# Graph attention layer: projection, normalisation, edge softmax, segment aggregation and residual

A Trainium2 kernel in raw Bass, and a series of changes to it. Each change is traced through the code, then its result is given.

The kernel first walks all chunks of `U` rows per partition, gathering source rows of `x`, projecting them into `src_rows` and `src_score`, and storing a normalised residual result for every node. A second pass gathers destination rows, forms edge scores from `attr`, carries a running maximum and running sums along the edges, and scatters finished rows over `out`. Pool issues the indirect gathers and scatters through an eight-slot ring, `gathered`, with index columns held in `row_idx` and `scatter_idx` and staged into `idx_now` and `out_idx_now`. The sync engine moves nodes, edge attributes and stored rows, while PE, ACT and DVE transpose, project, take roots and combine. Counting semaphores such as `rows_gathered`, `turned`, `attr_in`, `final_done` and `rows_scattered` order the engines.

## The inputs

The reference program's inputs, by name, type and shape:

~~~text
x: float32 [100000, 64]
src: int32 [50000]
dst: int32 [50000]
edge_attr_16: float32 [50000, 16]
L0_gnn_W_node: float32 [64, 64]
L0_gnn_W_edge: float32 [16, 4]
L0_gnn_attn_src: float32 [4, 16]
L0_gnn_attn_dst: float32 [4, 16]
L0_gnn_ln_gamma: float32 [64]
L0_gnn_ln_beta: float32 [64]
~~~

## The kernel

This version passes the check below. Parts that the changes do not touch are left out, as marked.

~~~python
import concourse.bass as bass
from concourse import mybir
from contextlib import ExitStack
OWN_STEP = 6 + 4 * 3
OWN_CHUNK = 21
class Steps:
    def __init__(self, engine, sem):
        self.engine, self.sem, self.base, self.n = engine, sem, 0, 0
    def enter(self, step, first, per_step):
        self.before, self.per_step = self.base + self.n, per_step
        self.base, self.n = per_step * step + (self.before - per_step * first), 0
    def leave(self, turns):
        assert self.n == self.per_step, (self.n, self.per_step)
        self.base, self.n = self.before + self.per_step * turns, 0
    def link(self, instruction):
        instruction.then_inc(self.sem, 1)
        self.n += 1
        self.engine.wait_ge(self.sem, self.base + self.n)
def wait(engine, sem, value):
    if not (isinstance(value, int) and value <= 0):
        engine.wait_ge(sem, value)
class Unit:
    def __init__(self, u, kind, idx, turn, slot, ring, half=0):
        self.u, self.kind, self.idx, self.turn = u, kind, idx, turn
        self.slot, self.ring, self.half = slot, ring, half
def gnn_layer_kernel(nc, x, src, dst, edge_attr, w_node, w_edge, attn_src, attn_dst, gamma, beta, out):
    f32, i32 = mybir.dt.float32, mybir.dt.int32
    ALU, ACT, AX = mybir.AluOpType, mybir.ActivationFunctionType, mybir.AxisListType
    P = 128
    N, F = x.shape
    E, ED = edge_attr.shape
    H = w_edge.shape[1]
    HD = F // H
    EPS_LN, EPS_SOFTMAX, NEG_SLOPE = 1e-5, 1e-8, 0.2
    U = 14
    EDGES = -(-E // (P * U)) * U
    CHUNKS = EDGES // U
    LAST_E = E - (P - 1) * EDGES
    ROWS = N // P // 2 * 2
    DC = 2 * U
    REST = ROWS - (CHUNKS - 1) * DC
    TAIL = N - P * ROWS
    PT = TAIL // 2
    assert CHUNKS % 2 == 0 and 0 < LAST_E <= EDGES and U < REST and REST + 2 <= DC and TAIL % 2 == 0
    UNITS = 3 * CHUNKS
    SLOTS = 8
    SRC_TURNS, OFF = divmod(CHUNKS, SLOTS)
    FULL_A = LAST_E // U
    assert SLOTS % 2 == 0 and OFF * 2 == SLOTS and FULL_A % 2 == 1 and LAST_E % U
    STEPS = CHUNKS // 2
    ROWS_A = 112
    NONE = float(1 << 20)
    G = F + H
    BANK = 512
    UH = U // 2
    SQUARES = BANK + UH * G
    assert U * F <= SQUARES and SQUARES + U <= 2 * BANK and UH * G <= BANK and UH % 2 == 1
    ctx = ExitStack()
    with ctx:
        def sb(name, shape, dt=f32):
            return ctx.enter_context(nc.sbuf_tensor(name, shape, dt))
        def sem(name):
            return ctx.enter_context(nc.semaphore(name))
        src_rows = sb("src_rows", [P, EDGES, F])
        src_score = sb("src_score", [P, EDGES, H])
        row_idx = sb("row_idx", [P, 2 * EDGES], i32)
        dst_int = sb("dst_int", [P, EDGES + 2], i32)
        dst_f = sb("dst_f", [P, EDGES + 2])
        continues = sb("continues", [P, EDGES])
        head = sb("head", [P, EDGES + 1])
        head_end = sb("head_end", [P, EDGES])
        scatter_idx = sb("scatter_idx", [P, EDGES], i32)
        flag = dst_int[:, 0:EDGES].bitcast(f32)
        fix_idx = sb("fix_idx", [P, 1], i32)
# ... lines 75 to 89 left out
        wedge_b = sb("wedge_b", [P, ED, H])
        idx_now = sb("idx_now", [P, SLOTS, U], i32)
        out_idx_now = sb("out_idx_now", [P, SLOTS, U], i32)
        gathered = sb("gathered", [P, SLOTS, U, F])
        attr = sb("attr", [P, 2, U, ED])
# ... lines 95 to 122 left out
        R = G * (U + 1)
# ... lines 124 to 126 left out
        psT = ctx.enter_context(nc.psum_tensor("psT", [P, 1024], f32))
        psC = ctx.enter_context(nc.psum_tensor("psC", [P, 1024], f32))
        psH = [ctx.enter_context(nc.psum_tensor(f"psH{r}", [P, 1024], f32)) for r in range(2)]
# ... lines 130 to 178 left out
        PER_GATHER = 16 * U
        def unit1(s, i):
            if isinstance(s, int) and 6 * s + i >= UNITS:
                return unit2(0, 6 * s + i - UNITS)
            it, k = divmod(i, 3)
            return Unit(s * 6 + i, "node" if k else "src", s * 2 + it, s + it // 2, it % 2, i % 2, max(k - 1, 0))
        def unit2(s, j):
            return Unit(s * 2 + (UNITS + j), "dst", s * 2 + j, s + j // 2, j % 2, j % 2)
# ... lines 187 to 196 left out
        def gathered_rows(u):
            return gathered[:, bass.ds((u.idx + CHUNKS) % SLOTS, 1)].rearrange("p s k f -> p (s k) f")
        def ends_ps(n):
            return psT[0:G, n * P:(n + 1) * P] if n < 4 else psT[0:G, 512:512 + P]
        @block.sync
        def _(sp):
            def edge_parts(tile, dram, done):
                full = dram[0:(P - 1) * EDGES].rearrange("(p k) -> p k", p=P - 1)
                sp.dma_start(tile[0:ROWS_A], full[0:ROWS_A]).then_inc(done, 16)
                sp.dma_start(tile[ROWS_A:P - 1], full[ROWS_A:P - 1]).then_inc(done, 16)
                sp.dma_start(tile[P - 1:P, 0:LAST_E], dram[(P - 1) * EDGES:E].unsqueeze(0)).then_inc(done, 16)
            def load_attr(u, last_rows):
                to = attr[:, u.slot].rearrange("p k d -> p (k d)")
                cols = bass.ds(u.idx * (U * ED), U * ED)
                sp.dma_start(to[0:ROWS_A], attr_main[0:ROWS_A, cols]).then_inc(attr_in[u.slot], 16)
                sp.dma_start(to[ROWS_A:P - 1], attr_main[ROWS_A:P - 1, cols]).then_inc(attr_in[u.slot], 16)
                if last_rows:
                    sp.dma_start(to[P - 1:P, 0:last_rows * ED],
                                 attr_last[bass.ds(u.idx * (U * ED), last_rows * ED)].unsqueeze(0))\
                        .then_inc(attr_in[u.slot], 16)
                else:
                    sp.sem_inc(attr_in[u.slot], 16)
            def load_nodes(u):
                to = (2 * u.slot + u.half) * (U * F)
                sp.dma_start(nodes[:, to:to + U * F], x_main[:, bass.ds(u.idx * (DC * F) + u.half * (U * F), U * F)])\
                    .then_inc(nodes_in[u.slot][u.half], 16)
            sp.wait_ge(pads_set, 2)
            edge_parts(row_idx[:, 0:EDGES], src, src_in)
            for i in (1, 2, 4, 5):
                load_nodes(unit1(0, i))
            sp.dma_start(w_two[0:F, :], w_node).then_inc(weights_in, 16)
            sp.dma_start(w_two[F:P, :], w_node).then_inc(weights_in, 16)
            for n, a in enumerate((attn_src, attn_dst)):
                sp.dma_start(attn_b[:, n, :], a.rearrange("h d -> (h d)").partition_broadcast(P)).then_inc(weights_in, 16)
            sp.dma_start(gamma_b[:, :], gamma.partition_broadcast(P)).then_inc(weights_in, 16)
            sp.dma_start(beta_b[:, :], beta.partition_broadcast(P)).then_inc(weights_in, 16)
            sp.dma_start(wedge_b[:, :, :].rearrange("p d h -> p (d h)"),
                         w_edge.rearrange("d h -> (d h)").partition_broadcast(P)).then_inc(weights_in, 16)
            for j in range(2):
                load_attr(unit2(0, j), U)
            edge_parts(dst_int[:, 1:EDGES + 1], dst, dst_in)
            for to, at in ((dst_int[1:P, 0:1], EDGES - 1), (dst_int[0:P - 1, EDGES + 1:EDGES + 2], EDGES)):
                step = dst[at:at + (P - 2) * EDGES + 1:EDGES]
                sp.dma_start(to, step.unsqueeze(1), allow_slow_non_contiguous=True).then_inc(dst_in, 16)
            def store(u):
                sp.wait_ge(rows_done, u.idx * 2 + (u.half + 1))
                sp.dma_start(out_main[:, bass.ds(u.idx * (DC * F) + u.half * (U * F), U * F)],
                             done_rows[:, u.half].rearrange("p j f -> p (j f)")).then_inc(rows_stored[u.half], 16)
            with sp.Fori(0, STEPS - 2) as s:
                for i in (1, 2, 4, 5):
                    store(unit1(s, i))
                    load_nodes(unit1(s, i + 6))
            for t in range(CHUNKS - 4, CHUNKS - 1):
                for i in (1, 2):
                    store(unit1(0, 3 * t + i))
                    if t + 2 < CHUNKS - 1:
                        load_nodes(unit1(0, 3 * (t + 2) + i))
                    elif t + 2 == CHUNKS - 1:
                        base, at = DC * F, (CHUNKS - 1) * DC * F
                        if i == 1:
                            sp.dma_start(nodes[:, base:base + U * F], x_main[:, at:at + U * F]).then_inc(nodes_in[1][0], 16)
                            continue
                        sp.dma_start(nodes[:, base + U * F:base + REST * F], x_main[:, at + U * F:ROWS * F])\
                            .then_inc(nodes_in[1][1], 16)
                        sp.dma_start(nodes[0:PT, base + REST * F:base + (REST + 2) * F], x_tail).then_inc(nodes_in[1][1], 16)
            at, left = (CHUNKS - 1) * DC * F, REST - U
            store(unit1(0, UNITS - 2))
            sp.wait_ge(rows_done, 2 * CHUNKS)
            sp.dma_start(out_main[:, at + U * F:ROWS * F],
                         done_rows[:, 1, 0:left, :].rearrange("p j f -> p (j f)")).then_inc(rows_stored[1], 16)
            sp.dma_start(out_tail, done_rows[0:PT, 1, left:left + 2, :].rearrange("p j f -> p (j f)"))\
                .then_inc(rows_stored[1], 16)
            for half in range(2):
                sp.wait_ge(rows_stored[half], 16 * (CHUNKS + half))
            def next_attr(s, last_rows):
                for j in range(2):
                    u = unit2(s, j)
                    sp.wait_ge(args_ready, u.idx - 1)
                    load_attr(u, last_rows[j])
            with sp.Fori(1, FULL_A // 2) as s:
                next_attr(s, (U, U))
            next_attr(FULL_A // 2, (U, LAST_E % U))
            with sp.Fori(FULL_A // 2 + 1, STEPS) as s:
                next_attr(s, (0, 0))
        @block.gpsimd
        def _(pool):
            def group(transfer, meanwhile, at):
                for k in range(U):
                    if k == at:
                        meanwhile()
                    transfer(k)
            def gather(slot, meanwhile, place=None, at=4):
                place = slot if place is None else place
                group(lambda k: nc.gpsimd.indirect_dma_start(
                    out=gathered[:, slot, k, :], out_offset=None, in_=x[:, :],
                    in_offset=bass.IndirectOffsetOnAxis(ap=idx_now[:, place, k:k + 1], axis=0),
                    bounds_check=N - 1, oob_is_err=False).then_inc(rows_gathered[slot], 16), meanwhile, at)
            def scatter(slot, place, meanwhile):
                group(lambda k: nc.gpsimd.indirect_dma_start(
                    out=out[:, :],
                    out_offset=bass.IndirectOffsetOnAxis(ap=out_idx_now[:, place, k:k + 1], axis=0),
                    in_=gathered[:, slot, k, :], in_offset=None,
                    bounds_check=N - 1, oob_is_err=False).then_inc(rows_scattered[slot], 16), meanwhile, 4)
            def report(turn, slot):
                pool.wait_ge(rows_gathered[slot], (turn + 1) * PER_GATHER)
                pool.sem_inc(units_gathered, 1)
            def stage(now, indices, unit, first, end):
                nc.gpsimd.tensor_copy(now[:, first:end, :].rearrange("p s k -> p (s k)"),
                                      indices[:, bass.ds(unit * U, (end - first) * U)]).then_inc(idx_staged, 1)
                pool.wait_ge(idx_staged, 1)
                pool.sem_clear(idx_staged)
            pool.wait_ge(src_in, 48)
            stage(idx_now, row_idx, 0, 0, SLOTS)
            gather(0, lambda: None)
            nc.gpsimd.memset(ident[:, :], 0.0).then_inc(pool_const, 1)
            pool.wait_ge(pool_const, 1)
            nc.gpsimd.affine_select(out=ident[:, :], in_=ident[:, :], compare_op=ALU.not_equal, fill=1.0, base=0,
                                    pattern=[[-1, P]], channel_multiplier=1).then_inc(pool_const, 1)
            for slot in range(1, SLOTS - 1):
                gather(slot, lambda: report(0, slot - 1))
            pool.wait_ge(flags_ready, 1)
            def before_turn(turn):
                pool.wait_ge(turned, 3 * SLOTS * (turn - 1) + 1)
                report(turn - 1, SLOTS - 2)
                stage(idx_now, row_idx, turn * SLOTS, 0, SLOTS - 1)
            def within_turn(turn, slot):
                pool.wait_ge(turned, 3 * SLOTS * (turn - 1) + (3 * slot + 4))
                if slot == 0:
                    report(turn - 1, SLOTS - 1)
                    stage(idx_now, row_idx, turn * SLOTS + (SLOTS - 1), SLOTS - 1, SLOTS)
                else:
                    report(turn, slot - 1)
            gather(SLOTS - 1, lambda: before_turn(1))
            with pool.Fori(1, SRC_TURNS + 1) as turn:
                for slot in range(SLOTS - 1):
                    gather(slot, lambda: within_turn(turn, slot))
                gather(SLOTS - 1, lambda: before_turn(turn + 1))
            for slot in range(OFF - 1):
                gather(slot, lambda: within_turn(SRC_TURNS + 1, slot))
            gather(OFF - 1, lambda: report(SRC_TURNS + 1, OFF - 2))
            stage(out_idx_now, scatter_idx, 0, SLOTS - 1, SLOTS)
            stage(out_idx_now, scatter_idx, 1, 0, SLOTS - 1)
            for half in range(2):
                pool.wait_ge(rows_stored[half], 16 * (CHUNKS + half))
            pool.wait_ge(final_done, 1)
            scatter(OFF, SLOTS - 1, lambda: None)
            def next_finished(chunk):
                pool.wait_ge(final_done, chunk + 1)
                pool.sem_inc(scatters_begun, 1)
            def while_scattering(turn, place, places):
                pool.wait_ge(rows_scattered[(OFF + place) % SLOTS], (turn + 1) * PER_GATHER)
                before = CHUNKS + SLOTS + place - 1
                report(turn + before // SLOTS, before % SLOTS)
                if place == 0:
                    stage(idx_now, row_idx, turn * SLOTS + (CHUNKS + SLOTS), 0, places)
            def while_gathering(turn, place, places):
                if place == 0:
                    stage(out_idx_now, scatter_idx, turn * SLOTS + SLOTS, SLOTS - 1, SLOTS)
                if place == SLOTS - 1:
                    stage(out_idx_now, scatter_idx, turn * SLOTS + (SLOTS + 1), 0, SLOTS - 1)
                elif place < places - 1:
                    next_finished(turn * SLOTS + (place + 2))
            def scatters_and_gathers(turn, places):
                next_finished(turn * SLOTS + 1)
                for place in range(places):
                    scatter((OFF + place + 1) % SLOTS, place, lambda: while_scattering(turn, place, places))
                    gather((OFF + place) % SLOTS, lambda: while_gathering(turn, place, places), place, U - 1)
            turns, left = divmod(CHUNKS - SLOTS, SLOTS)
            with pool.Fori(0, turns) as turn:
                scatters_and_gathers(turn, SLOTS)
            scatters_and_gathers(turns, left)
            for c in range(CHUNKS - SLOTS + 1, CHUNKS):
                def meanwhile():
                    if c == CHUNKS - SLOTS + 1:
                        report(2 * CHUNKS // SLOTS - 1, SLOTS - 1)
                        first = (turns + 1) * SLOTS + 1
                        stage(out_idx_now, scatter_idx, first, 0, CHUNKS - first)
                pool.wait_ge(final_done, c + 1)
                scatter((OFF + c) % SLOTS, (c - 1) % SLOTS, meanwhile)
            pool.wait_ge(fix_done, 1)
            nc.gpsimd.indirect_dma_start(
                out=out[:, :], out_offset=bass.IndirectOffsetOnAxis(ap=fix_idx[:, 0:1], axis=0),
                in_=fix_row[:, :], in_offset=None, bounds_check=N - 1, oob_is_err=False).then_inc(fix_scattered, 16)
            for slot in range(SLOTS):
                pool.wait_ge(rows_scattered[slot], (CHUNKS + slot) // SLOTS * PER_GATHER)
            pool.wait_ge(fix_scattered, 16)
        @block.tensor
        def _(pe):
            def turn(u, slot):
                if u.kind != "node":
                    pe.wait_ge(units_gathered, u.idx + (1 if u.kind == "src" else CHUNKS + 1))
                else:
                    last = isinstance(u.idx, int) and u.u == UNITS - 1
                    pe.wait_ge(nodes_in[u.slot][u.half], 16 * (u.turn + 1 + last))
                pe.wait_ge(turned_copied, u.u)
                if u.kind != "node":
                    rows = gathered[:, slot]
                else:
                    rows = nodes_v[:, u.slot, u.half * U:(u.half + 1) * U, :]
                for m in range(U // 2):
                    last = nc.tensor.transpose(psT[:, m * P:(m + 1) * P],
                                               rows[:, 2 * m:2 * m + 2, :].rearrange("p j f -> p (j f)"), ident[:, :])
                last.then_inc(turned, 1)
            def take_mean(u):
                pe.wait_ge(turned_copied, u.u + 1)
                pe.wait_ge(relu_ready, u.u)
                for a in range(0, U * F, 512):
                    b = min(a + 512, U * F)
                    last = nc.tensor.matmul(psC[:, a:b], center[:, :], xT[:, u.ring, a:b], start=True, stop=True)
                last.then_inc(centered, 1)
            def project(u):
                pe.wait_ge(relu_ready, u.u + 1)
                pe.wait_ge(h_free, u.u + 1)
                ps = psH[u.ring]
                def edge_rows(m, first, end):
                    at = 2 * m + first
                    col = at * G if at < UH else BANK + (at - UH) * G
                    w = w_pair_edge[:, int(u.kind == "dst"), first:end].rearrange("p r g -> p (r g)")
                    nc.tensor.matmul(ps[:, col:col + (end - first) * G], relu[:, u.ring, m * P:(m + 1) * P], w,
                                     start=True, stop=True)
                for m in range(U // 2):
# ... lines 418 to 420 left out
                    elif 2 * m + 1 == UH:
                        edge_rows(m, 0, 1)
                        edge_rows(m, 1, 2)
                    else:
                        edge_rows(m, 0, 2)
                    last = nc.tensor.matmul(ps[:, SQUARES + 2 * m:SQUARES + 2 * (m + 1)],
# ... lines 427 to 431 left out
            turn(unit1(0, 0), 0)
            turn(unit1(0, 1), None)
            pe.wait_ge(const_ready, 1)
            take_mean(unit1(0, 0))
            with pe.Fori(0, SRC_TURNS) as t:
                for i in range(3 * SLOTS):
                    turn(unit1(t * (SLOTS // 2), i + 2), (i + 2) // 3 % SLOTS)
                    take_mean(unit1(t * (SLOTS // 2), i + 1))
                    project(unit1(t * (SLOTS // 2), i))
            for i in range(3 * OFF):
                s = SRC_TURNS * (SLOTS // 2)
                if i + 2 < 3 * OFF:
                    turn(unit1(s, i + 2), (i + 2) // 3)
                if i + 1 < 3 * OFF:
                    take_mean(unit1(s, i + 1))
                project(unit1(s, i))
            def chunk(u, slot):
                turn(u, slot)
                take_mean(u)
                project(u)
            for j in range(OFF):
                chunk(unit2(0, j), OFF + j)
            with pe.Fori(0, SRC_TURNS) as t:
                for j in range(SLOTS):
                    chunk(unit2(t * (SLOTS // 2) + OFF // 2, j), j)
            pe.wait_ge(ends_ready, 1)
            for n in range(5):
# ... lines 459 to 463 left out
        def _(act):
            def copy_turned(u):
                act.wait_ge(turned, u.u + 1)
                nc.scalar.copy(xT[:, u.ring, :], psT[:, 0:U * F]).then_inc(turned_copied, 1)
            def square_and_relu(u):
                act.wait_ge(centered, u.u + 1)
                nc.scalar.square(squares[:, u.ring, :], psC[:, 0:U * F])
                nc.scalar.activation(relu[:, u.ring, :], psC[:, 0:U * F], ACT.Relu).then_inc(relu_ready, 1)
            def square_h(u):
                act.wait_ge(h_ready, u.u + 1)
                if u.kind == "node":
                    nc.scalar.square(work[:, u.ring, :], psH[u.ring][:, 0:U * F]).then_inc(h_squared, 1)
            def root(u):
                act.wait_ge(var_ready, u.u + 1)
                nc.scalar.sqrt(std[:, u.ring, :], var[:, u.ring, :]).then_inc(std_ready, 1)
            def step(s, i):
                root(unit1(s, i - 2))
                copy_turned(unit1(s, i + 1))
                square_and_relu(unit1(s, i))
                square_h(unit1(s, i - 1))
# ... lines 484 to 488 left out
            square_h(unit1(0, 0))
            with act.Fori(0, STEPS - 1) as s:
                for i in range(2, 8):
                    step(s, i)
            for i in range(2, 5):
                step(STEPS - 1, i)
            root(unit1(STEPS - 1, 3))
            square_and_relu(unit1(STEPS - 1, 5))
            square_h(unit1(STEPS - 1, 4))
            root(unit1(STEPS - 1, 4))
            square_h(unit1(STEPS - 1, 5))
            root(unit1(STEPS - 1, 5))
            def chunk(u, ahead):
                root(u)
# ... lines 503 to 517 left out
            square_and_relu(unit2(0, 0))
            with act.Fori(0, STEPS - 1) as s:
                for j in range(2):
                    chunk(unit2(s, j), unit2(s, j + 1))
            chunk(unit2(STEPS - 1, 0), unit2(STEPS - 1, 1))
            chunk(unit2(STEPS - 1, 1), None)
            act.wait_ge(ends_turned, 1)
            nc.scalar.copy(ends_t[:, 0:4, :].rearrange("p n q -> p (n q)"), psT[0:G, 0:512])
# ... lines 526 to 533 left out
        def _(dve):
            V = nc.vector
            own = Steps(dve, dve_steps)
            link = own.link
            V.memset(row_idx[96:P, 0:EDGES], 0).then_inc(pads_set, 1)
            V.memset(dst_int[:, :], int(NONE)).then_inc(pads_set, 1)
            V.memset(center[:, :], 0.0)
# ... lines 541 to 550 left out
            link(V.tensor_reduce(w_row[:, 0:1], w_two[:, :], AX.X, ALU.add))
            V.tensor_scalar(w_row[:, 1:2], w_row[:, 0:1], 1.0 / F, None, ALU.mult)
            for n in range(2):
                V.tensor_tensor(attn_w[:, n, :], w_two[:, :], attn_b[:, n, :], ALU.mult)
            link(V.memset(w_row[:, 2:3], 0.0))
            for r in range(2):
                lo = r * F
                V.tensor_scalar(w_pair_centered[lo:lo + F, lo:lo + F], w_two[lo:lo + F, :],
                                w_row[lo:lo + F, 1:2], None, ALU.subtract)
                for n in range(2):
                    V.tensor_copy(w_pair_edge[lo:lo + F, n, r, 0:F], w_two[lo:lo + F, :])
# ... lines 562 to 573 left out
            V.tensor_tensor(continues[:, :], here, prev, ALU.is_equal)
            V.tensor_scalar(head[:, 0:EDGES], here, dst_f[:, 0:1], None, ALU.is_equal)
            V.tensor_scalar(row_idx[:, EDGES:2 * EDGES], here, float(N - 1), None, ALU.min)
            link(V.tensor_tensor(flag, here, nxt, ALU.not_equal))
            V.memset(continues[:, 0:1], 0.0)
# ... lines 579 to 581 left out
            link(V.scalar_tensor_tensor(flag, here, NONE, flag, ALU.subtract, ALU.mult))
            V.tensor_scalar(scatter_idx[:, :], flag, NONE, None, ALU.add)
            link(V.tensor_tensor(fix_f[:, 0:1], here[:, EDGES - 1:EDGES], nxt[:, EDGES - 1:EDGES], ALU.is_equal))
            link(V.tensor_tensor(fix_f[:, 1:2], fix_f[:, 0:1], head[:, EDGES - 1:EDGES], ALU.mult))
            link(V.tensor_tensor(fix_f[:, 2:3], head[:, 0:1], fix_f[:, 1:2], ALU.is_gt))
            link(V.scalar_tensor_tensor(fix_f[:, 3:4], here[:, 0:1], NONE, fix_f[:, 2:3], ALU.subtract, ALU.mult))
            V.tensor_scalar(fix_idx[:, :], fix_f[:, 3:4], NONE, None, ALU.add).then_inc(flags_ready, 1)
            def variances(u):
                dve.wait_ge(h_ready, u.u + 1)
                sq = psH[u.ring][:, SQUARES:SQUARES + U]
                if u.kind != "node":
                    V.tensor_scalar(var[:, u.ring, :], sq, 1.0 / F, EPS_LN, ALU.mult, ALU.add).then_inc(var_ready, 1)
                    return
                dve.wait_ge(h_squared, u.idx * 2 + (u.half + 1))
                V.tensor_scalar(part[:, 0, :], sq, EPS_LN / F, EPS_LN * EPS_LN, ALU.mult, ALU.add)
                link(V.tensor_reduce(part[:, 1, :], work[:, u.ring, :].rearrange("p (j f) -> p j f", f=F), AX.X, ALU.add))
                V.scalar_tensor_tensor(var[:, u.ring, :], part[:, 1, :], 1.0 / F, part[:, 0, :],
                                       ALU.mult, ALU.add).then_inc(var_ready, 1)
            def wide(ap, n=F):
                return ap.unsqueeze(2).broadcast_to([P, U, n])
            def every(ap):
                return ap.unsqueeze(1).broadcast_to([P, U, F])
            def edges_of(u):
                return psH[u.ring][:, :].rearrange("p (b c) -> p b c", b=2)[:, :, 0:UH * G]\
                    .rearrange("p b (j g) -> p b j g", g=G)
            def halves(ap):
                return ap.rearrange("p (b j) f -> p b j f", b=2)
            def wide_halves(ap, n):
                return ap.rearrange("p (b j) -> p b j", b=2).unsqueeze(3).broadcast_to([P, 2, UH, n])
            def scale(u):
                dve.wait_ge(std_ready, u.u + 1)
                link(V.reciprocal(rstd[:, u.ring, :], std[:, u.ring, :]))
                if u.kind == "src":
                    at = bass.ds(u.idx * U, U)
                    V.tensor_tensor(halves(src_score[:, at, :]), edges_of(u)[:, :, :, F:G],
                                    wide_halves(rstd[:, u.ring, :], H), ALU.mult)
                    V.tensor_tensor(halves(src_rows[:, at, :]), edges_of(u)[:, :, :, 0:F],
                                    wide_halves(rstd[:, u.ring, :], F), ALU.mult).then_inc(h_free, 1)
                    return
# ... lines 621 to 623 left out
            def add_residual(u):
                if u.kind == "src":
                    return
                y = done_rows[:, u.half]
                x_rows = nodes_v[:, u.slot, u.half * U:(u.half + 1) * U, :]
                dve.wait_ge(h_free, u.u + 3)
                link(V.tensor_tensor(y, y, every(gamma_b[:, :]), ALU.mult))
                link(V.tensor_tensor(y, y, every(beta_b[:, :]), ALU.add))
                V.tensor_tensor(y, y, x_rows, ALU.add).then_inc(rows_done, 1)
            def step(s, i):
                variances(unit1(s, i))
                add_residual(unit1(s, i - 1))
                scale(unit1(s, i))
            variances(unit1(0, 0))
            scale(unit1(0, 0))
            for i in range(1, 7):
                step(0, i)
            with dve.Fori(1, STEPS - 1) as s:
                own.enter(s, 1, OWN_STEP)
                for i in range(1, 7):
                    step(s, i)
                own.leave(STEPS - 2)
            for i in range(1, 6):
                step(STEPS - 1, i)
            add_residual(unit1(STEPS - 1, 5))
            dve.wait_ge(rows_done, 2 * CHUNKS)
            link(V.memset(sums[:, :, U:U + 1], 0.0))
            def heads(ap):
                return ap.unsqueeze(2).broadcast_to([P, H, HD, U])
            def output(u, n):
                y = done_rows[:, u.slot, :, :]
                agg = work[:, 0, :].rearrange("p (j f) -> p j f", f=F)
                if isinstance(u.idx, int) and u.idx < 2:
                    dve.wait_ge(rows_stored[u.slot], 16 * (CHUNKS + u.slot))
                if isinstance(u.idx, int) and u.idx == 0:
                    V.tensor_copy(first_x[:, :], gathered[:, OFF, 0, :])
                    V.tensor_scalar(first_h[:, :], edges_of(u)[:, 0, 0, 0:F], rstd[:, 0, 0:1], None, ALU.mult)
                V.tensor_tensor(halves(y), edges_of(u)[:, :, :, 0:F], wide_halves(rstd[:, 0, :], F),
                                ALU.mult).then_inc(h_free, 1)
                dve.wait_ge(h_free, u.u + 3)
                link(V.tensor_tensor(y, y, agg, ALU.add))
                link(V.tensor_reduce(mean[:, :], y, AX.X, ALU.add))
                link(V.tensor_scalar(mean[:, :], mean[:, :], 1.0 / F, None, ALU.mult))
                V.tensor_tensor(y, y, wide(mean[:, :]), ALU.subtract).then_inc(y_centered, 1)
                dve.wait_ge(y_squared, n)
# ... lines 669 to 676 left out
            def chunk(u):
                at = bass.ds(u.idx * U, U)
                V.tensor_copy(score[:, :, 0:1], peak[:, :, U:U + 1])
                V.tensor_copy(terms[:, :, 0:1], sums[:, :, U:U + 1])
                V.tensor_copy(cont4[:, :, 1:U + 1], continues[:, at].unsqueeze(1).broadcast_to([P, H, U]))
                tmp = work[:, 1, :].rearrange("p (k h d) -> p k h d", h=H, d=ED)
                dve.wait_ge(attr_in[u.slot], 48 * (u.turn + 1))
# ... lines 684 to 686 left out
                link(V.tensor_reduce(escore[:, :, :].rearrange("p h k -> p k h"), tmp, AX.X, ALU.add))
                V.tensor_tensor(raw[:, :, :], src_score[:, at, :].rearrange("p k h -> p h k"), escore[:, :, :], ALU.add)
                variances(u)
                dve.wait_ge(std_ready, u.u + 1)
# ... lines 691 to 700 left out
                link(V.tensor_tensor(args[:, 1], peak[:, :, 0:U], peak[:, :, 1:U + 1], ALU.subtract))
                V.tensor_scalar(args[:, 1], args[:, 1], 0.0, None, ALU.min).then_inc(args_ready, 1)
                dve.wait_ge(exps_ready, u.idx + 1)
                V.tensor_tensor(decay4[:, :, 1:U + 1], exps[:, 1], cont4[:, :, 1:U + 1], ALU.mult).then_inc(decay_ready, 1)
                V.tensor_copy(terms[:, F:G, 1:U + 1], exps[:, 0])
                for h in range(H):
                    last = V.tensor_tensor(terms[:, h * HD:(h + 1) * HD, 1:U + 1],
                                           src_rows[:, at, h * HD:(h + 1) * HD].rearrange("p k d -> p d k"),
                                           exps[:, 0, h, :].unsqueeze(1).broadcast_to([P, HD, U]), ALU.mult)
                link(last)
# ... lines 711 to 713 left out
                V.tensor_tensor(decay[:, :, 0:U], sums[:, :, 1:U + 1],
                                head_end[:, at].unsqueeze(1).broadcast_to([P, G, U]), ALU.mult)
                V.tensor_tensor(peak_t[:, :, :], peak[:, :, 1:U + 1],
                                head_end[:, at].unsqueeze(1).broadcast_to([P, H, U]), ALU.mult)
                link(V.tensor_scalar(inv[:, :, :], sums[:, F:G, 1:U + 1], EPS_SOFTMAX, None, ALU.add))
                V.tensor_reduce(head_add[:, 0:G], decay[:, :, 0:U], AX.X, ALU.add)
                V.tensor_reduce(head_add[:, G:G + H], peak_t[:, :, :], AX.X, ALU.add)
# ... lines 721 to 729 left out
            for j in range(2):
                chunk(unit2(0, j))
            with dve.Fori(1, STEPS) as s:
                own.enter(s, 1, 2 * OWN_CHUNK)
                for j in range(2):
# ... lines 735 to 750 left out
            link(V.tensor_tensor(line[:, 3, 0:P], last_peak, line[:, 0, 1:P + 1], ALU.subtract))
            V.tensor_scalar(line[:, 2:4, 0:P], line[:, 2:4, 0:P], 0.0, None, ALU.min).then_inc(fix_args, 1)
            dve.wait_ge(fix_exps, 1)
            V.tensor_tensor(line[:, 6, 0:P], line[:, 4, 0:P], whole, ALU.mult)
# ... lines 755 to 781 left out
_INS = ['x', 'src', 'dst', 'edge_attr_16', 'L0_gnn_W_node', 'L0_gnn_W_edge', 'L0_gnn_attn_src',
        'L0_gnn_attn_dst', 'L0_gnn_ln_gamma', 'L0_gnn_ln_beta']
def kernel(**inputs):
# ... lines 785 to 790 left out
    for name in _INS:
        a = _np.ascontiguousarray(inputs[name])
        arrays[f"in_{name}_dram"] = a
        args.append(nc.dram_tensor(f"in_{name}_dram", a.shape, _mybir.dt.from_np(a.dtype), kind="ExternalInput").ap())
    out = nc.dram_tensor("out_0_dram", inputs["x"].shape, _mybir.dt.float32, kind="ExternalOutput").ap()
# ... lines 796 to 799 left out
~~~

## The check

Each version is built for the chip and then run in the instruction-level simulator with its race detector on. The run must end, and the outputs must be finite and agree with the reference within bounds. A version can fail by a data race (a PSUM bank conflict among them), a semaphore race, a deadlock, NaN or inf, wrong values, a read of memory that it has not written, or a refusal by the build. The simulator fills memory that was never written with NaN and refuses most reads of bytes that still belong to an earlier tile.

## Change 1, to the kernel above

~~~diff
--- before.py
+++ after.py
@@ -285,16 +285,16 @@
                     if k == at:
                         meanwhile()
                     transfer(k)
-            def gather(slot, meanwhile, place=None, at=4):
-                place = slot if place is None else place
+            def gather(slot, meanwhile, index=None, at=4):
+                index = idx_now[:, slot, :] if index is None else index
                 group(lambda k: nc.gpsimd.indirect_dma_start(
                     out=gathered[:, slot, k, :], out_offset=None, in_=x[:, :],
-                    in_offset=bass.IndirectOffsetOnAxis(ap=idx_now[:, place, k:k + 1], axis=0),
+                    in_offset=bass.IndirectOffsetOnAxis(ap=index[:, k:k + 1], axis=0),
                     bounds_check=N - 1, oob_is_err=False).then_inc(rows_gathered[slot], 16), meanwhile, at)
-            def scatter(slot, place, meanwhile):
+            def scatter(slot, index, meanwhile):
                 group(lambda k: nc.gpsimd.indirect_dma_start(
                     out=out[:, :],
-                    out_offset=bass.IndirectOffsetOnAxis(ap=out_idx_now[:, place, k:k + 1], axis=0),
+                    out_offset=bass.IndirectOffsetOnAxis(ap=index[:, k:k + 1], axis=0),
                     in_=gathered[:, slot, k, :], in_offset=None,
                     bounds_check=N - 1, oob_is_err=False).then_inc(rows_scattered[slot], 16), meanwhile, 4)
             def report(turn, slot):
@@ -306,14 +306,13 @@
                 pool.wait_ge(idx_staged, 1)
                 pool.sem_clear(idx_staged)
             pool.wait_ge(src_in, 48)
-            stage(idx_now, row_idx, 0, 0, SLOTS)
-            gather(0, lambda: None)
+            gather(0, lambda: None, row_idx[:, 0:U])
             nc.gpsimd.memset(ident[:, :], 0.0).then_inc(pool_const, 1)
             pool.wait_ge(pool_const, 1)
             nc.gpsimd.affine_select(out=ident[:, :], in_=ident[:, :], compare_op=ALU.not_equal, fill=1.0, base=0,
                                     pattern=[[-1, P]], channel_multiplier=1).then_inc(pool_const, 1)
             for slot in range(1, SLOTS - 1):
-                gather(slot, lambda: report(0, slot - 1))
+                gather(slot, lambda: report(0, slot - 1), row_idx[:, slot * U:(slot + 1) * U])
             pool.wait_ge(flags_ready, 1)
             def before_turn(turn):
                 pool.wait_ge(turned, 3 * SLOTS * (turn - 1) + 1)
@@ -326,7 +325,7 @@
                     stage(idx_now, row_idx, turn * SLOTS + (SLOTS - 1), SLOTS - 1, SLOTS)
                 else:
                     report(turn, slot - 1)
-            gather(SLOTS - 1, lambda: before_turn(1))
+            gather(SLOTS - 1, lambda: before_turn(1), row_idx[:, (SLOTS - 1) * U:SLOTS * U])
             with pool.Fori(1, SRC_TURNS + 1) as turn:
                 for slot in range(SLOTS - 1):
                     gather(slot, lambda: within_turn(turn, slot))
@@ -334,12 +333,11 @@
             for slot in range(OFF - 1):
                 gather(slot, lambda: within_turn(SRC_TURNS + 1, slot))
             gather(OFF - 1, lambda: report(SRC_TURNS + 1, OFF - 2))
-            stage(out_idx_now, scatter_idx, 0, SLOTS - 1, SLOTS)
             stage(out_idx_now, scatter_idx, 1, 0, SLOTS - 1)
             for half in range(2):
                 pool.wait_ge(rows_stored[half], 16 * (CHUNKS + half))
             pool.wait_ge(final_done, 1)
-            scatter(OFF, SLOTS - 1, lambda: None)
+            scatter(OFF, scatter_idx[:, 0:U], lambda: None)
             def next_finished(chunk):
                 pool.wait_ge(final_done, chunk + 1)
                 pool.sem_inc(scatters_begun, 1)
@@ -350,7 +348,7 @@
                 if place == 0:
                     stage(idx_now, row_idx, turn * SLOTS + (CHUNKS + SLOTS), 0, places)
             def while_gathering(turn, place, places):
-                if place == 0:
+                if place == 0 and places == SLOTS:
                     stage(out_idx_now, scatter_idx, turn * SLOTS + SLOTS, SLOTS - 1, SLOTS)
                 if place == SLOTS - 1:
                     stage(out_idx_now, scatter_idx, turn * SLOTS + (SLOTS + 1), 0, SLOTS - 1)
@@ -359,8 +357,10 @@
             def scatters_and_gathers(turn, places):
                 next_finished(turn * SLOTS + 1)
                 for place in range(places):
-                    scatter((OFF + place + 1) % SLOTS, place, lambda: while_scattering(turn, place, places))
-                    gather((OFF + place) % SLOTS, lambda: while_gathering(turn, place, places), place, U - 1)
+                    scatter((OFF + place + 1) % SLOTS, out_idx_now[:, place, :],
+                            lambda: while_scattering(turn, place, places))
+                    gather((OFF + place) % SLOTS, lambda: while_gathering(turn, place, places),
+                           idx_now[:, place, :], U - 1)
             turns, left = divmod(CHUNKS - SLOTS, SLOTS)
             with pool.Fori(0, turns) as turn:
                 scatters_and_gathers(turn, SLOTS)
@@ -369,10 +369,8 @@
                 def meanwhile():
                     if c == CHUNKS - SLOTS + 1:
                         report(2 * CHUNKS // SLOTS - 1, SLOTS - 1)
-                        first = (turns + 1) * SLOTS + 1
-                        stage(out_idx_now, scatter_idx, first, 0, CHUNKS - first)
                 pool.wait_ge(final_done, c + 1)
-                scatter((OFF + c) % SLOTS, (c - 1) % SLOTS, meanwhile)
+                scatter((OFF + c) % SLOTS, scatter_idx[:, c * U:(c + 1) * U], meanwhile)
             pool.wait_ge(fix_done, 1)
             nc.gpsimd.indirect_dma_start(
                 out=out[:, :], out_offset=bass.IndirectOffsetOnAxis(ap=fix_idx[:, 0:1], axis=0),
~~~

The first turn's gathers and the scatters of the first and last chunks now take their indices straight from `row_idx` and `scatter_idx`, and the matching `stage` calls go. Two things are to be checked: whether every place of `idx_now` and `out_idx_now` still read is staged first with the right chunk, and whether each slice of `row_idx` or `scatter_idx` read directly is complete and not being written.

The eight first-turn gathers read `row_idx` by slot, so `idx_now` has its first reader in turn 1. `before_turn(1)` puts units 8 to 14 into places 0 to 6, and `within_turn(1, 0)` puts unit 15 into place 7; later turns of the first pass repeat this, `while_scattering` stages the second pass's places at place 0 before their gathers, and each `stage` waits on `idx_staged`. The asserts make `OFF` 4, so `turns` is `SRC_TURNS - 1` and `left` is 4. Place p of `out_idx_now` serves chunk 8 * turn + p + 1: places 0 to 6 are staged from chunk 1 onward, and place 7 at place 0 of each full turn. The partial turn reads places 0 to 3 only, and the closing loop reads `scatter_idx`. Every place still read is staged first.

`pool.wait_ge(src_in, 48)` counts the three loads of `row_idx[:, 0:EDGES]`, which follow the pad memset through `pads_set`. DVE's `ALU.min` result goes to columns from `EDGES` on, so it misses these slices. DVE, a strict FIFO, writes `scatter_idx` ahead of the instruction that raises `flags_ready`, with linked instructions between, and Pool waits for that before any scatter. Both slices are complete.

Verdict: it passes the check.

Result: the version passed the check.

## Change 2, on top of change 1

~~~diff
--- before.py
+++ after.py
@@ -306,7 +306,8 @@
                 pool.wait_ge(idx_staged, 1)
                 pool.sem_clear(idx_staged)
             pool.wait_ge(src_in, 48)
-            gather(0, lambda: None, row_idx[:, 0:U])
+            stage(idx_now, row_idx, 0, 0, SLOTS)
+            gather(0, lambda: None)
             nc.gpsimd.memset(ident[:, :], 0.0).then_inc(pool_const, 1)
             pool.wait_ge(pool_const, 1)
             nc.gpsimd.affine_select(out=ident[:, :], in_=ident[:, :], compare_op=ALU.not_equal, fill=1.0, base=0,
~~~

The staging of the first `SLOTS` units into `idx_now` returns, and the gather of slot 0 reads its indices there, while slots 1 to `SLOTS - 1` still read `row_idx`. Two things are to be checked: whether `idx_now` slot 0 is written before `gather(0, ...)` reads it, and whether `before_turn(1)` overwrites `idx_now` only after that gather has finished.

`stage(idx_now, row_idx, 0, 0, SLOTS)` copies 8 * 14 = 112 columns of `row_idx` into all eight places. It runs behind `pool.wait_ge(src_in, 48)`, which counts the three 16-step loads of the source indices. The copy raises `idx_staged` on completion, and Pool waits for 1 and clears it before `gather(0, lambda: None)` issues its first transfer. Place 0 therefore holds unit 0 when it is read. The clear also means that the wait in the following `stage` pairs with its own copy.

Gather 0 adds 16 to `rows_gathered[0]` for each of 14 transfers, 224 in all, which is `PER_GATHER`. During `gather(1, ...)`, `report(0, 0)` waits for 1 * `PER_GATHER`, so all 14 transfers have landed, and their indices have been read, before Pool goes on. `before_turn(1)` comes later in Pool's program, inside the gather of slot 7, and only then copies units 8 to 14 over places 0 to 6. The gathers of slots 1 to 7 take their indices from `row_idx`, so that overwrite meets no pending reader.

Verdict: it passes the check.

Result: the version passed the check.

## Change 3, on top of change 1

~~~diff
--- before.py
+++ after.py
@@ -242,10 +242,17 @@
                 sp.wait_ge(rows_done, u.idx * 2 + (u.half + 1))
                 sp.dma_start(out_main[:, bass.ds(u.idx * (DC * F) + u.half * (U * F), U * F)],
                              done_rows[:, u.half].rearrange("p j f -> p (j f)")).then_inc(rows_stored[u.half], 16)
-            with sp.Fori(0, STEPS - 2) as s:
-                for i in (1, 2, 4, 5):
-                    store(unit1(s, i))
-                    load_nodes(unit1(s, i + 6))
+            def turn_over(s, last_rows):
+                for k in range(2):
+                    for i in (3 * k + 1, 3 * k + 2):
+                        store(unit1(s, i))
+                        load_nodes(unit1(s, i + 6))
+                    load_attr(unit1(s, 3 * k + 6), last_rows[k])
+            with sp.Fori(0, FULL_A // 2 - 1) as s:
+                turn_over(s, (U, U))
+            turn_over(FULL_A // 2 - 1, (U, LAST_E % U))
+            with sp.Fori(FULL_A // 2, STEPS - 2) as s:
+                turn_over(s, (0, 0))
             for t in range(CHUNKS - 4, CHUNKS - 1):
                 for i in (1, 2):
                     store(unit1(0, 3 * t + i))
@@ -259,6 +266,8 @@
                         sp.dma_start(nodes[:, base + U * F:base + REST * F], x_main[:, at + U * F:ROWS * F])\
                             .then_inc(nodes_in[1][1], 16)
                         sp.dma_start(nodes[0:PT, base + REST * F:base + (REST + 2) * F], x_tail).then_inc(nodes_in[1][1], 16)
+                if t + 2 < CHUNKS:
+                    load_attr(unit1(0, 3 * (t + 2)), 0)
             at, left = (CHUNKS - 1) * DC * F, REST - U
             store(unit1(0, UNITS - 2))
             sp.wait_ge(rows_done, 2 * CHUNKS)
~~~

The sync engine now also calls `load_attr` for later chunks during the first pass, between the row stores and node loads. Two things are to be checked: whether `attr[:, u.slot]` still holds a chunk's own edge attributes when `chunk(u)` reads it, and whether `attr_in[u.slot]` reaching `48 * (u.turn + 1)` means that chunk's load has landed.

Before its loops the sync engine calls `load_attr(unit2(0, j), U)`, which puts chunk 0 into `attr[:, 0]`. `unit1(s, 6)` is chunk 2s + 2 in that same slot, and `turn_over` loads it with no wait on `args_ready`. The first pass thus writes chunks 2, 4 and so on up to `CHUNKS - 2` over chunk 0, which the second pass has yet to use. Slot 0 no longer holds chunk 0's attributes.

Each call adds 48 to `attr_in[u.slot]`, so the first pass alone brings `attr_in[0]` to `48 * STEPS`, at least 288 for any `SRC_TURNS` of 1 or more, as `STEPS` is `4 * SRC_TURNS + 2`. In the second pass `next_attr` loads chunk 2 into `attr[:, 0]` once `args_ready` is 1. DVE's `chunk(unit2(1, 0))` waits for 48 * 2 = 96, a count reached long before. It can therefore read `attr[:, 0]` while the DMA into rows `0:ROWS_A` is still writing.

Read and write are unordered, a data race. Chunk 0's wrong attributes would show only when outputs are compared, after the detector has stopped the run.

Verdict: it fails with a data race.

Result: the version failed with a data race.

~~~text
RaceCondition: Single-core race (core 0)
READ(attr) without proper synchronization with prior op WRITE(attr) that updates attr_in0 to 688, but this READ only waited on attr_in0 >= 16. The prior op is SDMA packets on HWDGE queue of SP (qSPDynamicHW) engines 0,1,2,3,4,5,6,7,8,9,10,11,12,13,14,15 (#201 on engine 0).
Prior Instruction I-334 :  SP DMACopy out=[dt.float32@attr_set:[[448, 112], [1, 224]], R64[SP_bcreg0_lo:SP_bcreg0_hi]] in=[dt.float32@in_edge_attr_16_dram_set:R[SP_tmp_332][[6272, 112], [1, 224]], R64[SP_bcreg0_lo:SP_bcreg0_hi]] queue=qSPDynamicHW mode=Copy oob_is_err=True cce_op=AluOpType.bypass single_packet=False ant_dge_precooked=True  update:S[attr_in0]+=16
[cut]
~~~

## Change 4, on top of change 1

~~~diff
--- before.py
+++ after.py
@@ -312,7 +312,7 @@
             nc.gpsimd.affine_select(out=ident[:, :], in_=ident[:, :], compare_op=ALU.not_equal, fill=1.0, base=0,
                                     pattern=[[-1, P]], channel_multiplier=1).then_inc(pool_const, 1)
             for slot in range(1, SLOTS - 1):
-                gather(slot, lambda: report(0, slot - 1), row_idx[:, slot * U:(slot + 1) * U])
+                gather(slot, lambda: report(0, slot - 1))
             pool.wait_ge(flags_ready, 1)
             def before_turn(turn):
                 pool.wait_ge(turned, 3 * SLOTS * (turn - 1) + 1)
~~~

The first-turn gathers of slots 1 to `SLOTS - 2` go back to the default index, `idx_now[:, slot, :]`, while slots 0 and `SLOTS - 1` still read `row_idx`. Two things are to be checked: whether `before_turn(1)` restages `idx_now` only after those gathers have finished, and whether `idx_now` slots 1 to `SLOTS - 2` hold the first turn's indices when they start.

Each gather of slots 1 to 6 calls `report(0, slot - 1)` at k = 4, which waits for `PER_GATHER`, 224, on the slot before. `before_turn(1)` then calls `report(0, SLOTS - 2)` for slot 6 ahead of its `stage`. All seven earlier gathers have landed when places 0 to 6 are copied, so the restaging comes after those readers.

In the version it starts from, no `stage` call precedes the first gather: `gather(0, ...)` reads `row_idx[:, 0:U]` and Pool goes straight to `ident`. The earliest `stage` into `idx_now` sits in `before_turn(1)`, which runs inside the gather of slot 7. With `index=None`, `gather(1, ...)` takes `idx_now[:, 1, :]`. Its transfers k = 0 to 3 are issued even before its own `meanwhile`, and k = 0 reads `idx_now[:, 1, 0:1]`.

That column has never been written when the transfer uses it as row numbers. Slots 2 to 6 would do the same, but slot 1 is issued first, so the read of unwritten `idx_now` stops the run there.

Verdict: it reads memory that it has not written, or goes out of bounds.

Result: the version read memory that it had not written, or went out of bounds.

~~~text
RuntimeError: Attempt to read data for sbuf tensor idx_now (id: 32) accessed memory that's uninitialized
~~~

## Change 5, to the kernel above

~~~diff
--- before.py
+++ after.py
@@ -334,7 +334,6 @@
             for slot in range(OFF - 1):
                 gather(slot, lambda: within_turn(SRC_TURNS + 1, slot))
             gather(OFF - 1, lambda: report(SRC_TURNS + 1, OFF - 2))
-            stage(out_idx_now, scatter_idx, 0, SLOTS - 1, SLOTS)
             stage(out_idx_now, scatter_idx, 1, 0, SLOTS - 1)
             for half in range(2):
                 pool.wait_ge(rows_stored[half], 16 * (CHUNKS + half))
~~~

The `stage` call that copies the first chunk of `scatter_idx` into place `SLOTS - 1` of `out_idx_now` is removed before the scatters begin. Two things are to be checked: whether place `SLOTS - 1` of `out_idx_now` holds the first chunk's indices when `scatter(OFF, SLOTS - 1, ...)` reads it, and whether the remaining `stage` call still pairs its `idx_staged` increment, wait and clear.

`scatter(OFF, SLOTS - 1, lambda: None)` takes its destinations from `out_idx_now[:, place, k:k + 1]` with place 7. Ahead of it in Pool's program the only `stage` left for that buffer is `stage(out_idx_now, scatter_idx, 1, 0, SLOTS - 1)`, whose range 0 to 7, end excluded, fills places 0 to 6 with chunks 1 to 7. Place 7 gets its first copy in `while_gathering` at place 0, which belongs to `scatters_and_gathers` and comes after this scatter. The waits between, on `rows_stored` and `final_done`, order the rows and write no indices. At k = 0 the transfer therefore reads `out_idx_now[:, 7, 0:1]` with no writer before it.

The remaining `stage` raises `idx_staged` once, waits for 1 and clears it, so its pairing is intact and Pool does reach the scatter.

The first scatter reads index memory that was never written, and the run is refused there. Without that refusal, whatever bits lay in that place would serve as row numbers of `out`.

Verdict: it reads memory that it has not written, or goes out of bounds.

Result: the version read memory that it had not written, or went out of bounds.

~~~text
RuntimeError: Attempt to read data for sbuf tensor out_idx_now (id: 33) accessed memory that's uninitialized
~~~

## Change 6, to the kernel above

~~~diff
--- before.py
+++ after.py
@@ -350,7 +350,7 @@
                 if place == 0:
                     stage(idx_now, row_idx, turn * SLOTS + (CHUNKS + SLOTS), 0, places)
             def while_gathering(turn, place, places):
-                if place == 0:
+                if place == 0 and places == SLOTS:
                     stage(out_idx_now, scatter_idx, turn * SLOTS + SLOTS, SLOTS - 1, SLOTS)
                 if place == SLOTS - 1:
                     stage(out_idx_now, scatter_idx, turn * SLOTS + (SLOTS + 1), 0, SLOTS - 1)
~~~

Place `SLOTS - 1` of `out_idx_now` is now restaged in `while_gathering` only in turns with all `SLOTS` places, so the final partial turn skips it. Two things are to be checked: whether each full turn still stages that place before its own scatter reads it, and whether the closing loop over `c` finds the right chunk's indices wherever `(c - 1) % SLOTS` equals `SLOTS - 1`.

`places` is a Python number, so the loop over `turns` traces its body with `SLOTS` and keeps the call. At place 0 of full turn t it stages chunk 8t + 8 into place 7, and the scatter of place 7 comes seven places later. Full turns hold.

The asserts make `OFF` 4, so `left` is 4 and `CHUNKS` is 8 * turns + 12. The partial turn runs with `places` 4, scatters chunks 8 * turns + 1 to 8 * turns + 4, and now leaves place 7 alone. The closing loop runs c from 8 * turns + 5 to 8 * turns + 11. Its own `stage` fills places 0 to 2 with the last three chunks, and places 4 to 6 still hold theirs. At c = 8 * turns + 8, `(c - 1) % SLOTS` is 7, and that place still holds chunk 8 * turns.

The indices are written, and they are the row numbers or `NONE` values that an earlier scatter already took with `oob_is_err=False`, so all transfers complete and the counts are met. Chunk 8 * turns + 8's rows land on the destinations of chunk 8 * turns, and its own destinations miss theirs. `out` holds wrong values.

Verdict: it gives wrong values.

Result: the version gave wrong values.

~~~text
output 0 (100000, 64): relative error 1.552e-01 (under 2e-2 is asked for); farthest at (18480, 28): -2.342266798019409 for 5.709095001220703
~~~
